# A change to a kernel

A Trainium2 kernel in raw Bass. Each change is traced through the code before it is run; then its result is given, and at the end why.

## The inputs

From the reference program:

~~~python
kernel_name = 'mk_seq_postln_d4_jaxref_r8_10c649'
~~~

The reference program's inputs, by name, type and shape:

~~~text
L0_attn_x: float32 [2, 512, 256]
L0_attn_wq: float32 [256, 256]
L0_attn_wk: float32 [256, 256]
L0_attn_wv: float32 [256, 256]
L0_attn_wu: float32 [256, 256]
L0_attn_wo: float32 [256, 256]
L0_ffn_Wg: float32 [8, 256, 256]
L0_ffn_Wu: float32 [8, 256, 256]
L0_ffn_Wd: float32 [8, 256, 256]
L0_ffn_Ga: float32 [2, 256, 64]
L0_ffn_Gb: float32 [2, 64, 256]
L0_ffn_Ua: float32 [2, 256, 64]
L0_ffn_Ub: float32 [2, 64, 256]
L0_ffn_Da: float32 [2, 256, 64]
L0_ffn_Db: float32 [2, 64, 256]
L0_ffn_Wr: float32 [256, 8]
L0_ffn_temperature: float32 [1]
L1_attn_w_q: float32 [256, 2048]
L1_attn_w_kv: float32 [256, 1024]
L1_attn_w_dense: float32 [2048, 256]
L1_ffn_wg: float32 [32, 256]
L1_ffn_w1: float32 [32, 256, 96]
L1_ffn_v1: float32 [32, 256, 96]
L1_ffn_w2: float32 [32, 96, 256]
L2_attn_W_kvD: float32 [64, 256]
L2_attn_W_qD: float32 [64, 256]
L2_attn_W_kU: float32 [128, 64]
L2_attn_W_vU: float32 [256, 64]
L2_attn_W_qU: float32 [128, 64]
L2_attn_W_rk: float32 [128, 256]
L2_attn_W_rq: float32 [128, 64]
L2_attn_W_o: float32 [256, 256]
L2_ffn_w_up_q: int32 [1024, 256]
L2_ffn_w_up_scale: float32 [1024, 4]
L2_ffn_b_up: float32 [1024]
L2_ffn_w_up_lora_a: float32 [256, 16]
L2_ffn_w_up_lora_b: float32 [16, 1024]
L2_ffn_w_down_q: int32 [256, 1024]
L2_ffn_w_down_scale: float32 [256, 16]
L2_ffn_b_down: float32 [256]
L2_ffn_w_down_lora_a: float32 [1024, 16]
L2_ffn_w_down_lora_b: float32 [16, 256]
L3_attn_Wq: float32 [256, 2048]
L3_attn_Wk: float32 [256, 2048]
L3_attn_Wv: float32 [256, 2048]
L3_attn_Wo: float32 [2048, 256]
L3_attn_lambda_q1: float32 [64]
L3_attn_lambda_k1: float32 [64]
L3_attn_lambda_q2: float32 [64]
L3_attn_lambda_k2: float32 [64]
L3_attn_gn_weight: float32 [2048]
L3_attn_gn_bias: float32 [2048]
L3_ffn_w1: float32 [704, 256]
L3_ffn_w2: float32 [704, 256]
L3_ffn_w3: float32 [256, 704]
~~~

## The kernel

This version passes the check below. Parts that the changes do not touch are left out, as marked.

~~~python
import math
from contextlib import ExitStack
import concourse.bass as bass
from concourse import mybir
P = 128
F32 = mybir.dt.float32
BF16 = mybir.dt.bfloat16
I32 = mybir.dt.int32
F32R = mybir.dt.float32r
ALU = mybir.AluOpType
ACT = mybir.ActivationFunctionType
AX = mybir.AxisListType
D = 256
NT = 8
T = NT * P
DC = D // P
BATCH = 2
SEQ = T // BATCH
HALF = 512
QT = SEQ // P
# ... lines 21 to 25 left out
class Steps:
    def __init__(self, sem, base=0):
        self.sem, self.base, self.n = sem, base, 0
    def add(self, instruction):
# ... lines 30 to 34 left out
    def do(self, eng, instruction):
        self.add(instruction)
        self.wait(eng)
# ... lines 38 to 51 left out
    def sb(self, name, shape, dt=F32):
        return self.stack.enter_context(self.nc.sbuf_tensor(f"{self.name}_{name}", shape, dt))
    def sem(self, name):
        return self.nc.alloc_semaphore(f"{self.name}_{name}")
def product3(nc, out, stationary, moving, start, stop):
    (s_hi, s_lo), (m_hi, m_lo) = stationary, moving
    nc.tensor.matmul(out, s_hi, m_hi, start=start, stop=False)
    nc.tensor.matmul(out, s_hi, m_lo, start=False, stop=False)
    return nc.tensor.matmul(out, s_lo, m_hi, start=False, stop=stop)
# ... lines 61 to 70 left out
def keep_busy(nc, env, bank, n):
    for _ in range(n):
        nc.tensor.matmul(bank, env.identb[:], env.blank[:], start=True, stop=True)
class Closing:
    def __init__(self, nc, env, name, st, out, whole, acc, acc_ready, first_bank=0):
        self.nc, self.env, self.out, self.whole, self.acc, self.acc_ready = nc, env, out, whole, acc, acc_ready
        self.bank = env.bank[first_bank:first_bank + 4]
# ... lines 78 to 82 left out
        self.added, self.summed, self.aggregated, self.rooted = (st.sem(n) for n in ("added", "summed", "aggregated", "rooted"))
        self.inverted, self.shifted, self.normed, self.normed_act = (st.sem(n) for n in ("inverted", "shifted", "normed", "normed_act"))
# ... lines 85 to 87 left out
    def vector(self, dve):
        nc, env, x_tok = self.nc, self.env, self.env.x_tok
        for half in range(2):
            for t in range(4 * half, 4 * half + 5):
                if t < 4 * half + 4:
                    self.acc_ready(dve, t)
                    nc.vector.tensor_tensor(x_tok[:, t, :], self.acc(t), x_tok[:, t, :], ALU.add).then_inc(self.added, 1)
                if t > 4 * half:
                    dve.wait_ge(self.added, t)
                    nc.vector.bn_stats(self.stats[:, t - 1, :], x_tok[:, t - 1, :]).then_inc(self.summed, 1)
            dve.wait_ge(self.summed, 4 * half + 4)
            for t in range(4 * half, 4 * half + 4):
                nc.vector.bn_aggr(self.moments[:, t, :], self.stats[:, t, :]).then_inc(self.aggregated, 1)
        for half in range(2):
            tiles = slice(4 * half, 4 * half + 4)
            dve.wait_ge(self.rooted, half + 1)
            nc.vector.reciprocal(self.rstd[:, tiles], self.deviation[:, tiles]).then_inc(self.inverted, 1)
            dve.wait_ge(self.inverted, half + 1)
            nc.vector.scalar_tensor_tensor(self.shift[:, tiles], self.moments[:, tiles, 0], -1.0, self.rstd[:, tiles], ALU.mult,
                                           ALU.mult).then_inc(self.shifted, 1)
            for t in range(4 * half, 4 * half + 2):
                nc.vector.tensor_scalar(x_tok[:, t, :], x_tok[:, t, :], self.moments[:, t, 0:1], self.rstd[:, t:t + 1],
                                        ALU.subtract, ALU.mult).then_inc(self.normed, 1)
        if self.out is None:
            for half in range(2):
                cols = slice(half * HALF, (half + 1) * HALF)
                if self.whole:
                    dve.wait_ge(self.transposed, 2 * half + 2)
                    nc.vector.tensor_copy(env.x_feat[:, 1, cols], self.bank[2 * half + 1]).then_inc(self.whole_copied, 1)
                for c in range(DC):
                    dve.wait_ge(self.high_copied, 2 * half + c + 1)
                    nc.vector.tensor_tensor(env.x_lo[:, c, cols], env.x_feat[:, c, cols] if self.whole else self.bank[2 * half + c],
                                            env.x_hi[:, c, cols].bitcast(F32), ALU.subtract).then_inc(self.low_made, 1)
    def scalar(self, act):
        nc, env, x_tok = self.nc, self.env, self.env.x_tok
        for half in range(2):
            tiles = slice(4 * half, 4 * half + 4)
            act.wait_ge(self.aggregated, 4 * half + 4)
            nc.scalar.activation(self.deviation[:, tiles], self.moments[:, tiles, 1], ACT.Sqrt, bias=env.eps[:]).then_inc(self.rooted, 1)
        for half in range(2):
            act.wait_ge(self.shifted, half + 1)
            for t in range(4 * half + 2, 4 * half + 4):
                nc.scalar.activation(x_tok[:, t, :], x_tok[:, t, :], ACT.Identity, scale=self.rstd[:, t:t + 1],
                                     bias=self.shift[:, t:t + 1]).then_inc(self.normed_act, 1)
        if self.out is None:
            for half in range(2):
                cols = slice(half * HALF, (half + 1) * HALF)
                if self.whole:
                    act.wait_ge(self.transposed, 2 * half + 1)
                    nc.scalar.activation(env.x_feat[:, 0, cols], self.bank[2 * half], ACT.Copy).then_inc(self.feat_copied, 1)
                    act.wait_ge(self.feat_copied, half + 1)
                for c in range(DC):
                    if not self.whole:
                        act.wait_ge(self.transposed, 2 * half + c + 1)
                    elif c == 1:
                        act.wait_ge(self.whole_copied, half + 1)
                    nc.scalar.activation(env.x_hi[:, c, cols], env.x_feat[:, c, cols] if self.whole else self.bank[2 * half + c],
                                         ACT.Copy).then_inc(self.high_copied, 1)
    def tensor(self, pe, waiting=True):
        if self.out is None:
            if waiting:
                pe.wait_ge(self.added, 2)
                keep_busy(self.nc, self.env, self.bank[0], 10)
            for half in range(2):
                pe.wait_ge(self.normed, 2 * half + 2)
                pe.wait_ge(self.normed_act, 2 * half + 2)
                for c in range(DC):
                    for i in range(4):
                        last = self.nc.tensor.transpose(self.bank[2 * half + c][:, i * P:(i + 1) * P],
                                                        self.env.x_tok[:, 4 * half + i, c * P:(c + 1) * P], self.env.ident[:])
                    last.then_inc(self.transposed, 1)
            if waiting:
                keep_busy(self.nc, self.env, self.env.bank[7], 8)
    def sync(self, sp):
        if self.out is not None:
            for half in range(2):
                sp.wait_ge(self.normed, 2 * half + 2)
                sp.wait_ge(self.normed_act, 2 * half + 2)
                sp.dma_start(self.out[half * HALF:(half + 1) * HALF, :].rearrange("(t p) d -> p t d", p=P),
                             self.env.x_tok[:, 4 * half:4 * half + 4, :]).then_inc(self.stored, 16)
            sp.wait_ge(self.stored, 32)
def finish_layer(nc, env, name, nk, hidden, w, out=None, exact_w=False, whole=True, nxt=None):
    bank = env.bank
    SLOTS = min(nk, 4)
    with Stage(nc, name) as st:
        h_hi, h_lo = (st.sb(f"h_{n}", [P, SLOTS, T], F32R) for n in ("hi", "lo"))
        if not exact_w:
            w_hi, w_lo = (st.sb(f"w_{n}", [P, SLOTS, D], F32R) for n in ("hi", "lo"))
        h_high, w_high, h_split, w_split, used = (st.sem(n) for n in ("h_high", "w_high", "h_split", "w_split", "used"))
        projected = st.sem("projected")
        close = Closing(nc, env, name, st, out, whole, lambda t: bank[t][:, 0:D], lambda eng, t: eng.wait_ge(projected, t + 1))
        half_cols = lambda half: slice(half * HALF, (half + 1) * HALF)
        block = st.stack.enter_context(nc.Block())
        def wait_slot(eng, k):
            if k >= SLOTS:
                eng.wait_ge(used, k - SLOTS + 1)
        @block.tensor
        def _(pe):
            def product(k, t):
                tok, slot, start, stop = slice(t * P, (t + 1) * P), k % SLOTS, k == 0, k == nk - 1
# ... lines 188 to 203 left out
            for t in range(NT):
# ... lines 205 to 208 left out
                mm.then_inc(projected, 1)
            close.tensor(pe)
        @block.gpsimd
        def _(pool):
            if not exact_w:
                for k in range(nk):
                    pool.wait_ge(w_high, k + 1)
                    wait_slot(pool, k)
                    nc.gpsimd.tensor_tensor(w_lo[:, k % SLOTS], w[:, k, :], w_hi[:, k % SLOTS].bitcast(F32),
                                            ALU.subtract).then_inc(w_split, 1)
        @block.vector
        def _(dve):
            for k in range(nk):
                wait_slot(dve, k)
                for half in range(2):
                    dve.wait_ge(h_high, 2 * k + half + 1)
                    nc.vector.tensor_tensor(h_lo[:, k % SLOTS, half_cols(half)], hidden[:, k, half_cols(half)],
                                            h_hi[:, k % SLOTS, half_cols(half)].bitcast(F32), ALU.subtract).then_inc(h_split, 1)
            close.vector(dve)
        @block.scalar
        def _(act):
            for k in range(nk):
# ... lines 231 to 233 left out
                for half in range(2):
                    nc.scalar.activation(h_hi[:, k % SLOTS, half_cols(half)], hidden[:, k, half_cols(half)], ACT.Copy).then_inc(h_high, 1)
# ... lines 236 to 245 left out
        self.nc, self.env, self.name = nc, env, name
# ... lines 247 to 253 left out
        self.sem = {n: nc.alloc_semaphore(f"{self.name}_{n}") for n in self.SEMS}
# ... lines 255 to 270 left out
        sp.dma_start(t["before"][:], src["const_before"]).then_inc(self.sem["small_loaded"], 16)
# ... lines 272 to 279 left out
class GroupedPrefetch(Prefetch):
    HPG, HD, GROUPS = 4, 128, 4
    SHAPES = {"wq_g": ([P, DC, HPG * HD], F32), "wk_g": ([P, DC, HD], F32), "wv_g": ([P, DC, HD], F32),
              "wq_hi": ([P, DC, HPG * HD], F32R), "wq_lo": ([P, DC, HPG * HD], F32R),
              "wk_hi": ([P, DC, HD], F32R), "wk_lo": ([P, DC, HD], F32R), "zeros": ([P, 1, 1], F32)}
    SEMS = ("w_loaded", "zeroed", "w_rounded", "w_split")
    def load(self, sp, g=0):
# ... lines 287 to 289 left out
        sp.dma_start(self.t["wq_g"][:], wq[:, :, bass.ts(g, self.HPG * self.HD)]).then_inc(loaded, 16)
        sp.dma_start(self.t["wk_g"][:], wkv[:, :, bass.ts(g, self.HD)]).then_inc(loaded, 16)
        sp.dma_start(self.t["wv_g"][:], wkv[:, :, self.GROUPS * self.HD:][:, :, bass.ts(g, self.HD)]).then_inc(loaded, 16)
    def split(self, pool, g=0):
# ... lines 294 to 298 left out
        for n in "kq":
            raw = t[f"w{n}_g"]
            nc.gpsimd.tensor_tensor(t[f"w{n}_hi"][:], raw[:], t["zeros"][:].to_broadcast([P, DC, raw.shape[2]]), ALU.add).then_inc(rounded, 1)
        for i, n in enumerate("kq"):
            pool.wait_ge(rounded, g * 2 + (i + 1))
            nc.gpsimd.tensor_tensor(t[f"w{n}_lo"][:], t[f"w{n}_g"][:], t[f"w{n}_hi"][:].bitcast(F32), ALU.subtract).then_inc(self.sem["w_split"], 1)
    def split_part(self, pool, g, i):
        nc, t, rounded = self.nc, self.t, self.sem["w_rounded"]
        n = "kq"[i % 2]
        raw, high, low = (t[f"w{n}_{part}"] for part in ("g", "hi", "lo"))
        if i == 0:
            pool.wait_ge(self.sem["w_loaded"], g * 48 + 48)
        if i < 2:
            nc.gpsimd.tensor_tensor(high[:], raw[:], t["zeros"][:].to_broadcast([P, DC, raw.shape[2]]), ALU.add).then_inc(rounded, 1)
        else:
            pool.wait_ge(rounded, g * 2 + (i - 1))
            nc.gpsimd.tensor_tensor(low[:], raw[:], high[:].bitcast(F32), ALU.subtract).then_inc(self.sem["w_split"], 1)
# ... lines 316 to 329 left out
class LatentPrefetch(Prefetch):
    L = 64
# ... lines 332 to 356 left out
class LatentContext(Prefetch):
    SHAPES = {"ctx": ([P, DC, T], F32), "wo_t": ([P, DC, D], F32)}
class DifferentialPrefetch(Prefetch):
    HD = 128
    SHAPES = {"w": ([P, 2, 3, DC, HD], F32), "w_hi": ([P, 2, 2, DC, HD], F32R), "w_lo": ([P, 2, 2, DC, HD], F32R),
              "zeros": ([P, 1, 1], F32)}
    SEMS = ("w_loaded0", "w_loaded1", "zeroed", "w_rounded", "w_split")
    def load_head(self, sp, h, slot):
        for j, n in enumerate("kqv"):
            sp.dma_start(self.t["w"][:, slot, j], self.env.src[f"L3_attn_W{n}"].rearrange("(c p) e -> p c e", p=P)[:, :, bass.ts(h, self.HD)]
# ... lines 367 to 370 left out
    def split_head(self, pool, head, slot, loaded):
# ... lines 372 to 374 left out
        nc.gpsimd.tensor_tensor(wide(t["w_hi"][:, slot]), wide(t["w"][:, slot, 0:2]), t["zeros"][:].to_broadcast([P, 2 * DC, self.HD]),
                                ALU.add).then_inc(self.sem["w_rounded"], 1)
        pool.wait_ge(self.sem["w_rounded"], head + 1)
        nc.gpsimd.tensor_tensor(t["w_lo"][:, slot], t["w"][:, slot, 0:2], t["w_hi"][:, slot].bitcast(F32),
                                ALU.subtract).then_inc(self.sem["w_split"], 1)
# ... lines 380 to 395 left out
            sp.dma_start(nat[0:LAST, HC - 1, :], w[(HC - 1) * P:H, :]).then_inc(loaded, 16)
        sp.dma_start(self.t["w3_nat"][:], self.env.src["L3_ffn_w3"].rearrange("(c p) h -> p c h", p=P)).then_inc(self.sem["w_loaded2"], 16)
def linear_attention(nc, env, pre, nxt):
    bank, x_tok, ident, src = env.bank, env.x_tok, env.ident, env.src
    HEADS, HD = 16, 16
    names = ["L0_attn_wq", "L0_attn_wk", "L0_attn_wv", "L0_attn_wu", "L0_attn_wo"]
# ... lines 402 to 415 stand in the diff
        causal_f32 = st.sb("causal_f32", [P, P])
        with ExitStack() as inner:
            sem = lambda n: nc.alloc_semaphore(f"linatt_{n}")
            x_loaded = sem("x_loaded")
# ... lines 420 to 426 stand in the diff
            q_read = sem("q_read")
            kv_made = sem("kv_made")
            kv_read = sem("kv_read")
            u_made = sem("u_made")
            u_read = sem("u_read")
# ... lines 432 to 446 stand in the diff
                sp.dma_start(x_tok[:], src["L0_attn_x"].rearrange("b (t p) d -> p (b t) d", p=P)).then_inc(x_loaded, 16)
                for i, n in enumerate(names):
# ... lines 449 to 454 stand in the diff
                pool.dma_start(causal_f32[:], src["const_causal"]).then_inc(const_loaded, 16)
                pool.dma_start(env.head_mask[:], src["const_head_mask"]).then_inc(const_loaded, 16)
                nc.gpsimd.memset(env.blank[:], 0.0)
                nc.gpsimd.memset(env.eps[:], LN_EPS).then_inc(const_made, 1)
# ... lines 459 to 464 stand in the diff
                pe.wait_ge(const_loaded, 48)
                pe.wait_ge(x_loaded, 16)
                job = 0
                for c in range(DC):
                    for half in range(2):
                        for i in range(4):
                            last = nc.tensor.transpose(bank[job % 4][:, i * P:(i + 1) * P],
                                                       x_tok[:, 4 * half + i, c * P:(c + 1) * P], ident[:])
                        last.then_inc(transposed, 1)
                        job += 1
                for c, first in w_jobs:
                    pe.wait_ge(w_loaded[first // 2], 32)
                    pe.wait_ge(t_low_made, job - 3)
                    for i in range(4):
                        w, e = first + i // 2, i % 2
                        last = nc.tensor.transpose(bank[job % 4][:, i * P:(i + 1) * P],
                                                   w_nat[:, w, e, c * P:(c + 1) * P], ident[:])
                    last.then_inc(transposed, 1)
                    job += 1
                pe.wait_ge(w_loaded[2], 16)
                pe.wait_ge(t_low_made, job - 3)
                for i in range(4):
                    last = nc.tensor.transpose(bank[job % 4][:, i * P:(i + 1) * P],
                                               w_nat[:, 4, i % 2, (i // 2) * P:(i // 2 + 1) * P], ident[:])
# ... lines 489 to 495 stand in the diff
                    m, half = j // 2, j % 2
                    if j >= 2:
                        pe.wait_ge(q_read, j - 1)
                    for c in range(DC):
                        last = product3(nc, bank[j % 2][:], w_parts(c, slice(m * P, (m + 1) * P)),
                                        x_parts(c, slice(half * HALF, (half + 1) * HALF)), start=c == 0, stop=c == 1)
                    last.then_inc(q_made, 1)
                for t in range(NT):
                    if t >= 2:
                        pe.wait_ge(kv_read, t - 1)
                        pe.wait_ge(u_read, t - 1)
                    for c in range(DC):
                        last = product3(nc, bank[2 + t % 2][:], x_parts(c, slice(t * P, (t + 1) * P)),
                                        w_parts(c, slice(D, 3 * D)), start=c == 0, stop=c == 1)
                    last.then_inc(kv_made, 1)
                    for c in range(DC):
                        last = product3(nc, bank[4 + t % 2][:, 0:D], x_parts(c, slice(t * P, (t + 1) * P)),
# ... lines 513 to 516 left out
                    for c in range(DC):
                        for i in range(QT):
                            t = b * QT + i
                            last = nc.tensor.matmul(bank[6][:, (2 * b + c) * P:(2 * b + c + 1) * P],
                                                    k_tok[:, t, c * P:(c + 1) * P], v_tok[:, t, c * P:(c + 1) * P],
                                                    start=i == 0, stop=i == QT - 1)
                last.then_inc(outer_made, 1)
# ... lines 524 to 542 stand in the diff
                for c in range(DC):
                    for half in range(2):
                        act.wait_ge(transposed, job + 1)
                        nc.scalar.activation(env.x_hi[:, c, half * HALF:(half + 1) * HALF], bank[job % 4][:],
                                             ACT.Copy).then_inc(t_copied_act, 1)
                        job += 1
                for c, first in w_jobs:
                    act.wait_ge(transposed, job + 1)
                    nc.scalar.activation(w_hi[:, c, first * D:(first + 2) * D], bank[job % 4][:],
# ... lines 552 to 559 stand in the diff
                    nc.scalar.activation(q_feat[:, m, half * HALF:(half + 1) * HALF], bank[j % 2][:], ACT.Relu,
                                         scale=0.25).then_inc(q_read, 1)
# ... lines 562 to 577 stand in the diff
                parts = [(env.x_hi, env.x_lo, c, slice(half * HALF, (half + 1) * HALF)) for c in range(DC) for half in range(2)]
                parts += [(w_hi, w_lo, c, slice(first * D, (first + 2) * D)) for c, first in w_jobs]
# ... lines 580 to 585 stand in the diff
                    nc.vector.tensor_copy(v_tok[:, t, :], bank[2 + t % 2][:, D:2 * D]).then_inc(kv_read, 1)
                dve.wait_ge(outer_made, 1)
                nc.vector.tensor_tensor(kv[:].rearrange("p b c e -> p (b c) e"),
# ... lines 589 to 617 stand in the diff
    steps.do(dve, nc.vector.tensor_copy(parts[:, :, :, 1], rest))
    steps.do(dve, nc.vector.tensor_tensor(rest, rest, parts[:, :, :, 1], ALU.subtract))
    nc.vector.tensor_copy(parts[:, :, :, 2], rest).then_inc(made, 1)
class GatedExperts:
    LAG = 3
    def __init__(self, nc, env, st, name, ch, groups, load_inc, wb_slots, scaled_slots, w_nat=None, w_loaded=None):
        self.nc, self.env, self.CH, self.K, self.groups, self.load_inc = nc, env, ch, 2 * ch, groups, load_inc
# ... lines 625 to 629 left out
        self.gate = st.sb("gate", [P, 2, HALF])
        self.scaled = st.sb("scaled", [P, scaled_slots, T])
        self.wb = st.sb("wb", [P, wb_slots, T])
        self.h_hi = st.sb("h_hi", [P, 2, T], F32R)
        self.h_lo = st.sb("h_lo", [P, 2, T], F32R)
        self.d_hi = st.sb("d_hi", [P, 2, D], F32R)
        self.d_lo = st.sb("d_lo", [P, 2, D], F32R)
        self.zeros = st.sb("zeros", [P, HALF], BF16)
# ... lines 638 to 642 left out
        self.gate_read, self.mult, self.weighted = st.sem("gate_read"), st.sem("mult"), st.sem("weighted")
        self.h_high, self.h_split, self.d_high, self.d_split = (st.sem(n) for n in ("h_high", "h_split", "d_high", "d_split"))
        self.used, self.acc_made = st.sem("used"), st.sem("acc_made")
        self.acc = lambda t: env.bank[4 + t // 2][:, t % 2 * D:(t % 2 + 1) * D]
        self.close = Closing(nc, env, name, st, None, True, self.acc, lambda eng, t: eng.wait_ge(self.acc_made, t // 2 + 1))
    def turns(self, eng, turn):
# ... lines 649 to 651 left out
        with eng.Fori(1, n - 1) as i:
# ... lines 653 to 660 left out
    def wait_weights(self, eng, i, q):
        slot = q // self.CH % 2
        eng.wait_ge(self.w_loaded[slot], i * self.load_inc + (q // self.K + 1) * self.load_inc)
# ... lines 664 to 669 left out
    def split_low(self, dve, k, i, q):
# ... lines 671 to 673 left out
        self.nc.vector.tensor_tensor(self.w_lo[:, q % 2], self.weights(q), self.w_hi[:, q % 2].bitcast(F32),
                                     ALU.subtract).then_inc(self.w_split, 1)
    def hidden_high(self, act, k, q):
# ... lines 677 to 679 left out
        self.nc.scalar.activation(self.h_hi[:, q % 2], self.scaled[:, q % self.scaled_slots], ACT.Copy).then_inc(self.h_high, 1)
# ... lines 681 to 684 left out
    def down_low(self, pool, k, q, down_w):
# ... lines 686 to 688 left out
        self.nc.gpsimd.tensor_tensor(self.d_lo[:, q % 2:q % 2 + 1], down_w(k), self.d_hi[:, q % 2:q % 2 + 1].bitcast(F32),
                                     ALU.subtract).then_inc(self.d_split, 1)
    def hidden_low(self, dve, k, q):
# ... lines 692 to 694 left out
        self.nc.vector.tensor_tensor(self.h_lo[:, q % 2], self.scaled[:, q % self.scaled_slots], self.h_hi[:, q % 2].bitcast(F32),
                                     ALU.subtract).then_inc(self.h_split, 1)
    def scalar_program(self, act, down_w, after):
        def turn(k, i, q, last):
            for half in range(2):
# ... lines 700 to 702 left out
                self.nc.scalar.activation(self.gate[:, half, :], self.env.bank[2 * half], ACT.Silu).then_inc(self.gate_read, 1)
# ... lines 704 to 715 left out
        self.close.scalar(act)
    def vector_program(self, dve, between, clear=True):
        def turn(k, i, q, last):
            for half in range(2):
# ... lines 720 to 723 left out
                self.nc.vector.tensor_tensor(self.scaled[:, q % self.scaled_slots, half * HALF:(half + 1) * HALF], self.gate[:, half, :],
# ... lines 725 to 753 left out
        nc, env = self.nc, self.env
# ... lines 755 to 797 left out
def golden_experts(nc, env, pre, nxt):
    bank, x_feat, ident, src = env.bank, env.x_feat, env.ident, env.src
# ... lines 800 to 804 left out
    with Stage(nc, "golden") as st:
        w_router, temperature, before, lora_a, lora_b = (pre.t[n] for n in ("w_router", "temperature", "before", "lora_a", "lora_b"))
# ... lines 807 to 812 left out
        b_hi, b_lo = (st.sb(f"b_{n}", [P, 3, NL, D], F32R) for n in ("hi", "lo"))
# ... lines 814 to 827 left out
        sem = lambda n: nc.alloc_semaphore(f"golden_{n}")
# ... lines 829 to 873 left out
        def _(pool):
# ... lines 875 to 878 left out
            nc.gpsimd.tensor_tensor(b_lo[:], lora_b[:], b_hi[:].bitcast(F32), ALU.subtract).then_inc(b_low, 1)
# ... lines 880 to 927 left out
        def _(act):
            act.wait_ge(vec, 1)
            act.wait_ge(logits_made, 1)
            nc.scalar.activation(inh[:].rearrange("p t e -> p (t e)"), bank[4][:, 0:NT * E], ACT.Sigmoid,
                                 scale=inv_temp[:]).then_inc(inhibited, 1)
# ... lines 933 to 1023 left out
def grouped_attention(nc, env, pre, nxt):
    bank, x_feat, src = env.bank, env.x_feat, env.src
    HEADS, GROUPS, HD = 16, 4, 128
    HPG = HEADS // GROUPS
# ... lines 1028 to 1030 left out
    with Stage(nc, "gqa") as st:
# ... lines 1032 to 1036 left out
        with Stage(nc, "gqa_att") as at:
            q_hi, q_lo = (at.sb(f"q_{n}", [P, HPG, T], F32R) for n in ("hi", "lo"))
            k_hi, k_lo = (at.sb(f"k_{n}", [P, T], F32R) for n in ("hi", "lo"))
            v_hi, v_lo = (at.sb(f"v_{n}", [P, NT, HD], F32R) for n in ("hi", "lo"))
            PACKED = QT * (QT + 1) // 2 * P
            probs = at.sb("probs", [P, 2, PACKED])
            pt_hi, pt_lo = (at.sb(f"pt_{n}", [P, PACKED], F32R) for n in ("hi", "lo"))
# ... lines 1044 to 1053 left out
            inverted, probs_ready = sem("inverted"), sem("probs_ready")
# ... lines 1055 to 1188 left out
            def _(dve):
# ... lines 1190 to 1199 left out
                def lower_projection(g, j):
                    kind, h, half = jobs[j]
                    cols, tiles = slice(half * HALF, (half + 1) * HALF), slice(4 * half, 4 * half + 4)
# ... lines 1203 to 1238 left out
def top8_experts(nc, env, pre, nxt):
    bank, x_feat, ident, src = env.bank, env.x_feat, env.ident, env.src
    E, F = 32, 96
    EG = 4
    GROUPS = E // EG
# ... lines 1244 to 1369 left out
def latent_attention(nc, env, pre, nxt):
    bank, x_feat, ident, src = env.bank, env.x_feat, env.ident, env.src
    HEADS, HD, L = 16, 16, 64
# ... lines 1373 to 1386 left out
    with Stage(nc, "mla") as st:
        wo_t, ctx = nxt.t["wo_t"], nxt.t["ctx"]
        with Stage(nc, "mla_att") as at:
# ... lines 1390 to 1394 left out
            table = at.sb("table", [P, 1])
# ... lines 1396 to 1398 left out
            parts = at.sb("parts", [P, 2, 2, 2, T], F32R)
# ... lines 1400 to 1419 left out
            ctx_made, ctx_read, inverted = at.sem("ctx_made"), at.sem("ctx_read"), at.sem("inverted")
# ... lines 1421 to 1424 left out
            half_cols = lambda half: slice(half * HALF, (half + 1) * HALF)
# ... lines 1426 to 1568 left out
            def _(act):
# ... lines 1570 to 1575 left out
                for half in range(2):
                    act.wait_ge(latent_made, half + 1)
                    nc.scalar.activation(latent[:, half * HALF:(half + 1) * HALF], bank[4 + half], ACT.Copy,
                                         scale=latent_scale[:]).then_inc(latent_read, 1)
# ... lines 1580 to 1615 left out
            def _(dve):
# ... lines 1617 to 1653 left out
                def invert(p, chunks):
                    if p:
                        dve.wait_ge(ctx_read, p)
                    dve.wait_ge(ctx_made, p + 1)
                    for i in chunks:
                        nc.vector.reciprocal(inv[:, i * P:(i + 1) * P], bank[6][:, i * P:(i + 1) * P]).then_inc(inverted, 1)
# ... lines 1660 to 1680 left out
def four_bit_ffn(nc, env, pre, nxt):
    bank, x_tok, ident, src = env.bank, env.x_tok, env.ident, env.src
# ... lines 1683 to 1685 left out
    ctx, wo_t = pre.t["ctx"], pre.t["wo_t"]
    with Stage(nc, "q4") as st:
        down_t = st.sb("down_t", [P, HC, D])
        hidden = st.sb("hidden", [P, HC, T])
        with Stage(nc, "q4_up") as up:
            ctx_hi, ctx_lo = (up.sb(f"ctx_{n}", [P, DC, T], F32R) for n in ("hi", "lo"))
            wo_hi, wo_lo = (up.sb(f"wo_{n}", [P, DC, D], F32R) for n in ("hi", "lo"))
            zeros = up.sb("zeros", [P, HALF], BF16)
            up_hi, up_lo = (up.sb(f"up_{n}", [P, DC, H], F32R) for n in ("hi", "lo"))
# ... lines 1695 to 1711 left out
            cleared, ctx_high, wo_high, ctx_split, wo_split, projected = (
# ... lines 1713 to 1716 left out
            acc = lambda t: bank[4 + t // 2][:, t % 2 * D:(t % 2 + 1) * D]
            close = Closing(nc, env, "fin4", up, None, False, acc, lambda eng, t: eng.wait_ge(projected, t // 2 + 1), first_bank=4)
# ... lines 1719 to 1754 left out
            def _(pe):
# ... lines 1756 to 1778 left out
                for t in range(NT):
                    tok = slice(t * P, (t + 1) * P)
# ... lines 1781 to 1874 left out
def differential_attention(nc, env, pre, nxt):
    bank, psum, x_feat, ident, src = env.bank, env.psum, env.x_feat, env.ident, env.src
    HEADS, DH = 16, 64
    HD = 2 * DH
    LAMBDA_INIT = 0.8
# ... lines 1880 to 1882 left out
    with Stage(nc, "diff") as st:
# ... lines 1884 to 1889 left out
        with Stage(nc, "diff_att") as at:
# ... lines 1891 to 1896 left out
            wv_hi, wv_lo = (at.sb(f"wv_{n}", [P, DC, 2 * HD], F32R) for n in ("hi", "lo"))
# ... lines 1898 to 1914 left out
            inverted, ratioed, mixed_made = sem("inverted"), sem("ratioed"), sem("mixed_made")
# ... lines 1916 to 2219 left out
        with Stage(nc, "diff_norm") as no:
            w_hi, w_lo = (no.sb(f"w_{n}", [P, HEADS, D], F32R) for n in ("hi", "lo"))
            h_hi, h_lo = (no.sb(f"h_{n}", [P, 2, T], F32R) for n in ("hi", "lo"))
# ... lines 2223 to 2225 left out
            shift_hi, shift_lo = (no.sb(f"shift_{n}", [P, D], F32R) for n in ("hi", "lo"))
# ... lines 2227 to 2231 left out
            table = no.sb("table", [P, 1])
            gn_made, gn_read, vec, rooted, normed = (no.sem(n) for n in ("gn_made", "gn_read", "vec", "spread_rooted", "head_normed"))
# ... lines 2234 to 2237 left out
            acc = lambda t: bank[4 + t // 2][:, t % 2 * D:(t % 2 + 1) * D]
            close = Closing(nc, env, "fin6", no, env.out if env.last == 7 else None, False, acc,
# ... lines 2240 to 2300 left out
            def _(pe):
# ... lines 2302 to 2307 left out
                def transposes(h):
                    pe.wait_ge(normed, h + 1)
                    for half in range(2):
                        n = 2 * h + half
                        if half:
                            pe.wait_ge(normed_act, h + 1)
                        if n >= 4:
                            pe.wait_ge(h_low, n - 3)
                        elif n == 3:
                            pe.wait_ge(gn_read, 1)
                        for k in range(4):
                            last = nc.tensor.transpose(bank[n % 4][:, k * P:(k + 1) * P], ctx_tok[:, 4 * half + k, h, :], ident[:])
                        last.then_inc(feat_made, 1)
                def product(h, t):
                    tok = slice(t * P, (t + 1) * P)
# ... lines 2323 to 2344 left out
            def _(act):
# ... lines 2346 to 2349 left out
                nc.scalar.activation(gn[:].rearrange("p i h -> p (i h)"), bank[3][:, 0:2 * HEADS], ACT.Copy,
                                     scale=1.0 - LAMBDA_INIT).then_inc(gn_read, 1)
# ... lines 2352 to 2354 left out
                def normalise(h):
                    for t in ACT_TILES:
                        n = h * NT + t
                        last = nc.scalar.activation(ctx_tok[:, t, h, :], ctx_tok[:, t, h, :], ACT.Identity,
                                                    scale=var[:, n:n + 1], bias=spread[:, n:n + 1])
# ... lines 2360 to 2385 left out
def ternary_ffn(nc, env, pre, nxt):
    bank, ident, src = env.bank, env.ident, env.src
# ... lines 2388 to 2391 left out
    with Stage(nc, "tern") as st:
# ... lines 2393 to 2397 left out
        gate = st.sb("gate", [P, 2, HALF])
# ... lines 2399 to 2402 left out
        with ExitStack() as inner:
            sem = lambda n: inner.enter_context(nc.semaphore(f"tern_{n}"))
            filled, cleared, summed, total_made, vec, quantised = (sem(n) for n in ("filled", "cleared", "summed", "total_made", "vec", "quantised"))
            w_made, w_read, summed_act = sem("w_made"), sem("w_read"), sem("summed_act")
            x1_made, x2_made, gated, multiplied = sem("x1_made"), sem("x2_made"), sem("gated"), sem("multiplied")
# ... lines 2408 to 2519 left out
def program(nc, src, out, last=8):
    env = Env()
    env.golden = (1.0 / math.e, 0.5 - math.log(4.0 / 3.0), 0.5)
    env.src, env.out, env.last = src, out.rearrange("b s d -> (b s) d"), last
    with ExitStack() as keep:
        sb = lambda n, shape, dt=F32: keep.enter_context(nc.sbuf_tensor(n, shape, dt))
        env.x_tok = sb("x_tok", [P, NT, D])
        env.x_feat = sb("x_feat", [P, DC, T])
        env.x_hi = sb("x_hi", [P, DC, T], F32R)
        env.x_lo = sb("x_lo", [P, DC, T], F32R)
        env.ident = sb("ident", [P, P])
        env.head_mask = sb("head_mask", [P, P])
        env.identb = sb("identb", [P, P], BF16)
        env.causal = sb("causal", [P, P], BF16)
        env.eps = sb("eps", [P, 1])
        env.blank = sb("blank", [P, HALF], BF16)
        env.psum = keep.enter_context(nc.psum_tensor("psum", [P, 8, 512], F32))
        env.bank = [env.psum[:, i, :] for i in range(8)]
# ... lines 2538 to 2572 left out
def kernel(**inputs):
# ... lines 2574 to 2578 left out
    for name, a in {**inputs, **constants()}.items():
        arrays[f"in_{name}"] = np.ascontiguousarray(a)
        src[name] = nc.dram_tensor(f"in_{name}", a.shape, mybir.dt.from_np(arrays[f"in_{name}"].dtype),
# ... lines 2582 to 2586 left out
~~~

## The check

Each version is built for the chip and then run in the instruction-level simulator with its race detector on. The run must end, and the outputs must be finite and agree with the reference within bounds. A version can fail by a data race, a semaphore race, a deadlock, NaN or inf, wrong values, a read of memory that it has not written, or a refusal by the build. The simulator fills memory that was never written with NaN and refuses most reads of bytes that still belong to an earlier tile.

## Change 1, to the kernel above

~~~diff
--- before.py
+++ after.py
@@ -402,14 +402,15 @@
     with Stage(nc, "linatt") as st:
         w_nat = st.sb("w_nat", [P, 5, DC, D])
         w_hi, w_lo = (st.sb(f"w_{n}", [P, DC, 4 * D], F32R) for n in ("hi", "lo"))
-        wo_t = st.sb("wo_t", [P, DC, D])
+        wo_hi, wo_lo = (st.sb(f"wo_{n}", [P, DC, D], F32R) for n in ("hi", "lo"))
         q_feat = st.sb("q_feat", [P, DC, T])
         k_tok = st.sb("k_tok", [P, NT, D])
         v_tok = st.sb("v_tok", [P, NT, D])
         u_tok = st.sb("u_tok", [P, NT, D])
         o_tok = st.sb("o_tok", [P, NT, D])
         o_sq = st.sb("o_sq", [P, NT, D])
-        o_feat = st.sb("o_feat", [P, DC, T])
+        o_hi, o_lo = (st.sb(f"o_{n}", [P, DC, T], F32R) for n in ("hi", "lo"))
+        table = st.sb("table", [P, 1])
         kv = st.sb("kv", [P, BATCH, DC, P])
         norm = st.sb("norm", [P, NT * HEADS])
         rnorm = st.sb("rnorm", [P, NT * HEADS])
@@ -420,7 +421,7 @@
             const_loaded = sem("const_loaded")
             const_made = sem("const_made")
             w_loaded = [sem(f"w_loaded{i}") for i in range(3)]
-            transposed = sem("transposed")
+            transposed = sem("head_transposed")
             t_copied_act = sem("t_copied_act")
             t_low_made = sem("t_low_made")
             q_made = sem("q_made")
@@ -432,15 +433,24 @@
             outer_made = sem("outer_made")
             outer_read = sem("outer_read")
             o_made = sem("o_made")
-            o_read = sem("o_read")
             squared = sem("squared")
-            summed = sem("summed")
-            rooted = sem("rooted")
+            summed = sem("head_summed")
+            rooted = sem("head_rooted")
             scaled = sem("scaled")
             gated = sem("gated")
             vec = sem("vec")
             o_transposed = sem("o_transposed")
-            o_copied = sem("o_copied")
+            o_high, o_low = sem("o_high"), sem("o_low")
+            inverted, u_scaled, projected = sem("head_inverted"), sem("u_scaled"), sem("projected")
+            acc = lambda t: bank[4 + t // 2][:, t % 2 * D:(t % 2 + 1) * D]
+            close = Closing(nc, env, "fin0", st, env.out if env.last == 1 else None, True, acc,
+                            lambda eng, t: eng.wait_ge(projected, t // 2 + 1))
+            o_pair = lambda b: bank[b]
+            o_of = lambda t: bank[t // 2][:, t % 2 * D:(t % 2 + 1) * D]
+            of_heads = lambda a: a.rearrange("p (h e) -> p h e", e=HD)
+            rnorm_of = lambda t: rnorm[:, t * HEADS:(t + 1) * HEADS].unsqueeze(2).to_broadcast([P, HEADS, HD])
+            half_norm = lambda half: slice(half * QT * HEADS, (half + 1) * QT * HEADS)
+            half_cols = lambda half: slice(half * HALF, (half + 1) * HALF)
             block = inner.enter_context(nc.Block())
             @block.sync
             def _(sp):
@@ -449,6 +459,7 @@
                     sp.dma_start(w_nat[:, i], src[n].rearrange("(c p) d -> p c d", p=P)).then_inc(w_loaded[i // 2], 16)
                 if nxt:
                     nxt.load(sp)
+                close.sync(sp)
             @block.gpsimd
             def _(pool):
                 pool.dma_start(env.ident[:], src["const_ident"]).then_inc(const_loaded, 16)
@@ -459,6 +470,11 @@
                 pool.wait_ge(const_loaded, 48)
                 nc.gpsimd.tensor_copy(env.identb[:], env.ident[:]).then_inc(const_made, 1)
                 nc.gpsimd.tensor_copy(env.causal[:], causal_f32[:]).then_inc(const_made, 1)
+                pool.wait_ge(u_read, NT)
+                for half in range(2):
+                    pool.wait_ge(inverted, half + 1)
+                    for t in range(4 * half + 1, 4 * half + 4):
+                        nc.gpsimd.tensor_tensor(of_heads(u_tok[:, t, :]), of_heads(u_tok[:, t, :]), rnorm_of(t), ALU.mult).then_inc(u_scaled, 1)
             w_jobs = [(c, 2 * pair) for pair in range(2) for c in range(DC)]
             @block.tensor
             def _(pe):
@@ -489,7 +505,7 @@
                 last.then_inc(transposed, 1)
                 job += 1
                 pe.wait_ge(t_copied_act, job)
-                pe.wait_ge(t_low_made, job - 1)
+                pe.wait_ge(t_low_made, job)
                 x_parts = lambda c, cols: (env.x_hi[:, c, cols], env.x_lo[:, c, cols])
                 w_parts = lambda c, cols: (w_hi[:, c, cols], w_lo[:, c, cols])
                 for j in range(4):
@@ -524,19 +540,37 @@
                 pe.wait_ge(outer_read, 1)
                 pe.wait_ge(q_read, 4)
                 for t in range(NT):
-                    if t >= 2:
-                        pe.wait_ge(o_read, t - 1)
                     for c in range(DC):
-                        last = nc.tensor.matmul(bank[t % 2][:, c * P:(c + 1) * P], q_feat[:, c, t * P:(t + 1) * P],
+                        last = nc.tensor.matmul(o_of(t)[:, c * P:(c + 1) * P], q_feat[:, c, t * P:(t + 1) * P],
                                                 kv[:, t // QT, c, :], start=True, stop=True)
-                    last.then_inc(o_made, 1)
-                for j in range(4):
-                    half, c = j // 2, j % 2
+                    if t % 2:
+                        last.then_inc(o_made, 1)
+                pe.wait_ge(u_read, NT)
+                keep_busy(nc, env, bank[7], 10)
+                for b in range(4, 8):
+                    nc.tensor.matmul(bank[b], env.identb[:], env.blank[:], start=True, stop=False)
+                def transposes(half):
                     pe.wait_ge(gated, 4 * half + 4)
-                    for i in range(4):
-                        last = nc.tensor.transpose(bank[2 + j][:, i * P:(i + 1) * P],
-                                                   o_tok[:, 4 * half + i, c * P:(c + 1) * P], ident[:])
-                    last.then_inc(o_transposed, 1)
+                    for c in range(DC):
+                        for i in range(4):
+                            last = nc.tensor.transpose(bank[2 * half + c][:, i * P:(i + 1) * P],
+                                                       o_tok[:, 4 * half + i, c * P:(c + 1) * P], ident[:])
+                        last.then_inc(o_transposed, 1)
+                def products(tiles):
+                    pe.wait_ge(o_low, 2 * (tiles[0] // 4) + 2)
+                    for t in tiles:
+                        tok = slice(t * P, (t + 1) * P)
+                        for c in range(DC):
+                            last = product3(nc, acc(t), (o_hi[:, c, tok], o_lo[:, c, tok]), (wo_hi[:, c], wo_lo[:, c]), start=False,
+                                            stop=t % 2 == 1 and c == DC - 1)
+                        if t % 2:
+                            last.then_inc(projected, 1)
+                transposes(0)
+                products((0, 1))
+                transposes(1)
+                products((2, 3))
+                products((4, 5, 6, 7))
+                close.tensor(pe)
             @block.scalar
             def _(act):
                 job = 0
@@ -552,8 +586,7 @@
                                          ACT.Copy).then_inc(t_copied_act, 1)
                     job += 1
                 act.wait_ge(transposed, job + 1)
-                nc.scalar.activation(wo_t[:], bank[job % 4][:].rearrange("p (c e) -> p c e", c=DC),
-                                     ACT.Copy).then_inc(t_copied_act, 1)
+                nc.scalar.activation(wo_hi[:].rearrange("p c e -> p (c e)"), bank[job % 4][:], ACT.Copy).then_inc(t_copied_act, 1)
                 for j in range(4):
                     m, half = j // 2, j % 2
                     act.wait_ge(q_made, j + 1)
@@ -562,16 +595,24 @@
                 for t in range(NT):
                     act.wait_ge(u_made, t + 1)
                     nc.scalar.activation(u_tok[:, t, :], bank[4 + t % 2][:, 0:D], ACT.Silu).then_inc(u_read, 1)
-                for t in range(NT):
-                    act.wait_ge(o_read, t + 1)
-                    nc.scalar.activation(o_sq[:, t, :], o_tok[:, t, :], ACT.Square).then_inc(squared, 1)
-                act.wait_ge(summed, NT)
-                nc.scalar.activation(norm[:], norm[:], ACT.Sqrt, scale=1.0 / HD).then_inc(rooted, 1)
-                for j in range(4):
-                    half, c = j // 2, j % 2
-                    act.wait_ge(o_transposed, j + 1)
-                    nc.scalar.activation(o_feat[:, c, half * HALF:(half + 1) * HALF], bank[2 + j][:],
-                                         ACT.Copy).then_inc(o_copied, 1)
+                act.wait_ge(const_made, 1)
+                nc.scalar.activation(table[:], env.eps[:], ACT.Sqrt)
+                def square(b):
+                    act.wait_ge(o_made, b + 1)
+                    nc.scalar.activation(o_sq[:, 2 * b:2 * b + 2, :].rearrange("p t d -> p (t d)"), o_pair(b), ACT.Square).then_inc(squared, 1)
+                def root(half):
+                    act.wait_ge(summed, 2 * half + 2)
+                    nc.scalar.activation(norm[:, half_norm(half)], norm[:, half_norm(half)], ACT.Sqrt, scale=1.0 / HD).then_inc(rooted, 1)
+                for b in range(3):
+                    square(b)
+                root(0)
+                square(3)
+                root(1)
+                for half in range(2):
+                    for c in range(DC):
+                        act.wait_ge(o_transposed, 2 * half + c + 1)
+                        nc.scalar.activation(o_hi[:, c, half_cols(half)], bank[2 * half + c], ACT.Copy).then_inc(o_high, 1)
+                close.scalar(act)
             @block.vector
             def _(dve):
                 dve.wait_ge(const_made, 1)
@@ -580,6 +621,10 @@
                 for job, (hi, lo, c, cols) in enumerate(parts):
                     dve.wait_ge(t_copied_act, job + 1)
                     nc.vector.tensor_tensor(lo[:, c, cols], bank[job % 4], hi[:, c, cols].bitcast(F32), ALU.subtract).then_inc(t_low_made, 1)
+                job = len(parts)
+                dve.wait_ge(t_copied_act, job + 1)
+                nc.vector.tensor_tensor(wo_lo[:].rearrange("p c e -> p (c e)"), bank[job % 4],
+                                        wo_hi[:].bitcast(F32).rearrange("p c e -> p (c e)"), ALU.subtract).then_inc(t_low_made, 1)
                 for t in range(NT):
                     dve.wait_ge(kv_made, t + 1)
                     nc.vector.tensor_scalar(k_tok[:, t, :], bank[2 + t % 2][:, 0:D], 0.0, 0.25, ALU.max, ALU.mult)
@@ -589,29 +634,45 @@
                                         bank[6][:].rearrange("p (g e) -> p g e", g=4),
                                         env.head_mask[:].unsqueeze(1).to_broadcast([P, 4, P]),
                                         ALU.mult).then_inc(outer_read, 1)
-                for t in range(NT + 1):
-                    if t < NT:
-                        dve.wait_ge(o_made, t + 1)
-                        nc.vector.tensor_copy(o_tok[:, t, :], bank[t % 2][:, 0:D]).then_inc(o_read, 1)
-                    if t > 0:
-                        dve.wait_ge(squared, t)
-                        nc.vector.tensor_reduce(norm[:, (t - 1) * HEADS:t * HEADS],
-                                                o_sq[:, t - 1, :].rearrange("p (h e) -> p h e", e=HD), AX.X,
-                                                ALU.add).then_inc(summed, 1)
+                def sums(b):
+                    dve.wait_ge(squared, b + 1)
+                    nc.vector.tensor_reduce(norm[:, b * 2 * HEADS:(b + 1) * 2 * HEADS],
+                                            o_sq[:, 2 * b:2 * b + 2, :].rearrange("p t (h e) -> p (t h) e", e=HD), AX.X,
+                                            ALU.add).then_inc(summed, 1)
                 steps = Steps(vec)
-                dve.wait_ge(rooted, 1)
-                steps.do(dve, nc.vector.tensor_scalar(norm[:], norm[:], 1e-12, None, ALU.max))
-                steps.do(dve, nc.vector.reciprocal(rnorm[:], norm[:]))
+                def invert(half):
+                    dve.wait_ge(rooted, half + 1)
+                    steps.do(dve, nc.vector.tensor_scalar(norm[:, half_norm(half)], norm[:, half_norm(half)], 1e-12, None, ALU.max))
+                    nc.vector.reciprocal(rnorm[:, half_norm(half)], norm[:, half_norm(half)]).then_inc(inverted, 1)
+                def gate_first(half):
+                    t = 4 * half
+                    dve.wait_ge(inverted, half + 1)
+                    nc.vector.tensor_tensor(of_heads(o_tok[:, t, :]), of_heads(o_of(t)), rnorm_of(t), ALU.mult).then_inc(scaled, 1)
+                    dve.wait_ge(scaled, half + 1)
+                    nc.vector.tensor_tensor(o_tok[:, t, :], o_tok[:, t, :], u_tok[:, t, :], ALU.mult).then_inc(gated, 1)
+                def gate(t):
+                    dve.wait_ge(u_scaled, t // 4 * 3 + t % 4)
+                    nc.vector.tensor_tensor(o_tok[:, t, :], o_of(t), u_tok[:, t, :], ALU.mult).then_inc(gated, 1)
+                def lower(half):
+                    for c in range(DC):
+                        dve.wait_ge(o_high, 2 * half + c + 1)
+                        nc.vector.tensor_tensor(o_lo[:, c, half_cols(half)], bank[2 * half + c], o_hi[:, c, half_cols(half)].bitcast(F32),
+                                                ALU.subtract).then_inc(o_low, 1)
+                for b in range(3):
+                    sums(b)
+                invert(0)
+                sums(3)
                 dve.wait_ge(u_read, NT)
-                for t in range(NT + 1):
-                    if t < NT:
-                        heads = o_tok[:, t, :].rearrange("p (h e) -> p h e", e=HD)
-                        nc.vector.tensor_tensor(heads, heads, rnorm[:, t * HEADS:(t + 1) * HEADS].unsqueeze(2).to_broadcast([P, HEADS, HD]),
-                                                ALU.mult).then_inc(scaled, 1)
-                    if t > 0:
-                        dve.wait_ge(scaled, t)
-                        nc.vector.tensor_tensor(o_tok[:, t - 1, :], o_tok[:, t - 1, :], u_tok[:, t - 1, :], ALU.mult).then_inc(gated, 1)
-        finish_layer(nc, env, "fin0", DC, o_feat, wo_t, out=env.out if env.last == 1 else None)
+                gate_first(0)
+                for t in (1, 2, 3):
+                    gate(t)
+                invert(1)
+                gate_first(1)
+                lower(0)
+                for t in (5, 6, 7):
+                    gate(t)
+                lower(1)
+                close.vector(dve)
 def split_in_three(steps, dve, nc, parts, value, rest, made):
     steps.do(dve, nc.vector.tensor_copy(parts[:, :, :, 0], value))
     steps.do(dve, nc.vector.tensor_tensor(rest, value, parts[:, :, :, 0], ALU.subtract))
~~~

### Trace

1. Hunks, in order.
- Buffers: `wo_t` becomes `wo_hi`/`wo_lo`, `o_feat` becomes `o_hi`/`o_lo`, both F32R; `table` is new.
- Semaphores: several are renamed `head_*`; `o_read` and `o_copied` go; `o_high`, `o_low`, `head_inverted`, `u_scaled` and `projected` come. A `Closing` is built in stage `linatt`, with `acc` in banks 4 to 7.
- Sync: `close.sync(sp)`. Pool: multiplies six tiles of `u_tok` by `rnorm`.
- PE: `t_low_made` is awaited at `job`; o matmuls fill banks 0 to 3; `keep_busy` runs on bank 7; banks 4 to 7 are cleared; transposes and products follow, then `close.tensor`.
- ACT: `wo_hi` copy, Sqrt preload into `table`, squares per bank, roots per half, `o_high` copies, `close.scalar`.
- DVE: `wo_lo`, sums per bank, invert, gate, lower, `close.vector`. The `finish_layer` call goes.

2. wo split. The jobs are x 0 to 3, w 4 to 7 and wo 8, so wo sits in bank 0. ACT increments `t_copied_act` to 9. DVE has `len(parts)` = 8, waits for 9, reads bank 0 and makes `t_low_made` 9. PE then has `job` = 9 and waits for 9 on both. The first q product overwrites bank 0 only after that. Closed by `pe.wait_ge(t_low_made, job)`.

3. Removing `o_read`: do the o matmuls overwrite live data? Tiles 0 and 1 go to bank 0, 2 and 3 to bank 1, 6 and 7 to bank 3, each written once. Banks 0 and 1 last held q, released by `pe.wait_ge(q_read, 4)`. Banks 2 and 3 held kv; `pe.wait_ge(outer_read, 1)` follows DVE's `outer_made` wait, which comes after all its kv reads in queue order. DVE copies `v_tok` out of PSUM, and the outer multiply is issued behind those copies. `o_made` rises once per pair: 1, 2, 3, 4. `square(b)` waits for `b + 1`, so ACT opens bank b after both of its tiles.

4. Normalisation counts. `sums(0..2)` wait for `squared` 1, 2, 3; `root(0)` waits for `summed` 2 and `root(1)` for 4. `square(3)` comes after `root(0)`, which needs only sums 0 and 1. DVE reaches `invert(0)` after sums 0 to 2 and needs `rooted` 1. No cycle. Half 0 of `norm` is columns 0 to 63 and half 1 is 64 to 127. `steps.do` waits between max and reciprocal.

5. Pool scaling. Pool waits for `u_read` 8, then `inverted` 1, and scales tiles 1, 2, 3 (`u_scaled` 1 to 3); after `inverted` 2 it scales 5, 6, 7 (4 to 6). DVE's `t // 4 * 3 + t % 4` gives 1 for t = 1, 3 for t = 3, 4 for t = 5, 6 for t = 7. All operands are SBUF, so Pool touches no PSUM. Tiles 0 and 4 are scaled by DVE from `o_of(t)`, with a wait on `scaled` between the dependent instructions. `gated` is 4 after tile 3 and 8 after tile 7.

6. PE, ACT and DVE rotation. `transposes(0)` needs `gated` 4 and overwrites banks 0 and 1, already read by the square and the gates. ACT makes `o_high` 1, 2; `lower(0)` makes `o_low` 1, 2; `products((0, 1))` waits for 2. `transposes(1)` needs `gated` 8, which DVE reaches after `lower(0)`; that waits only on `transposes(0)`. Then `o_low` 4 comes from `lower(1)`. No cycle. On bank collisions, ACT copies bank 1 while DVE lowers bank 0; each DVE read follows ACT's copy of the same bank.

7. Accumulation in banks 4 to 7. Two token tiles share a bank. One `start=True` matmul of the blank over 512 columns opens each bank, and the products use `start=False`. The Trainium skill's PSUM page says a `first_mm` clears the whole bank's written bits, so a single opening per bank is a sound form. Old contents: banks 4 and 5 are released by `pe.wait_ge(u_read, NT)`, bank 6 by `outer_read`. Values add to zero.

8. New operands of those openings. `keep_busy` issues `nc.tensor.matmul(bank, env.identb[:], env.blank[:], start=True, stop=True)`, so PE now reads `env.identb` and `env.blank` inside the linatt block. Who writes them? Pool issues `nc.gpsimd.memset(env.blank[:], 0.0)`, then the eps memset with `const_made` 1, then `pool.wait_ge(const_loaded, 48)`, then `nc.gpsimd.tensor_copy(env.identb[:], env.ident[:]).then_inc(const_made, 1)`. The identity copy is therefore `const_made` 2.
Does PE wait for 2? Its printed waits before that `keep_busy` are `const_loaded`, `x_loaded`, `w_loaded`, `t_low_made`, `t_copied_act`, `q_read`, `kv_read`, `u_read` and `outer_read`. `const_loaded` 48 covers the DMAs, not the copy that starts after them. Lines 513 to 516 are left out; they must hold the rest of the u product, its `u_made` increment and the loop that binds `b`, which leaves little room.

9. Is there an indirect order? `kv_read` and `outer_read` come from DVE, whose sole wait on this counter is `dve.wait_ge(const_made, 1)`, at its start; that covers the eps memset and not the copy. `u_read` comes from ACT, whose `act.wait_ge(const_made, 1)` stands after the u loop and also asks only for 1. Pool's other new increment, `u_scaled`, follows the copy, but it reaches PE only through `gated`, after `keep_busy` and the bank openings. Formerly the first such matmul on the printed path was in `finish_layer`, after this block. So the write of `identb` and PE's read have no ordering chain. In time the copy runs long before, so values would be right, but nothing orders the two.

10. Remaining places. `Closing` in `linatt` takes semaphore names such as `linatt_summed`, and the `head_` renames avoid those clashes. `close.tensor` writes bank 0 after `added` 2, and banks 0 to 3 were read before `o_low` 4, awaited by the last products. The ACT preload reads `eps`, covered by `const_made` 1. The closing `keep_busy` is ordered after Pool's copy through `u_scaled` and `gated`.

11. Weighing: the counts, banks and accumulation close. The unordered read of `env.identb` by `keep_busy(nc, env, bank[7], 10)`, against Pool's copy at `const_made` 2, stays open on every schedule. The forecast is a data race reported on `identb`; the remaining doubt is a wait hidden in the four left-out lines.

Verdict before the run: it fails with a data race (chance of passing: 14 in 100).

### Result

The version failed with a data race.

~~~text
RaceCondition: Single-core race (core 0)
READ(identb) without proper synchronization with prior op WRITE(identb) which is Pool instruction #10, but this READ is only synchronized with Pool instructions through #9.
Prior Instruction I-85 :  PL TensorCopy wait:S[linatt_const_loaded]>=48 out=[dt.bfloat16@identb_set:[[128, 128], [1, 128]]] in=[dt.float32@ident_set:[[128, 128], [1, 128]]]  update:S[linatt_const_made]++1
Current Instruction I-318 :  PE Matmult wait:S[linatt_u_read]>=8 out=[dt.float32@psum_set+3584:[[4096, 128], [1, 512]]] in=[dt.bfloat16@blank_set:[[512, 128], [1, 512]], dt.bfloat16@identb_set:[[128, 128], [1, 128]]] start_tensor_calc=True stop_tensor_calc=True tile_size=(128, 128) tile_position=(0, 0) 
~~~

## Trying a fix

Steps 8 and 9 found this fault: Pool instruction #10, I-85, is the `identb` copy and carries the second `const_made` increment. PE's I-318 is the first `keep_busy` matmul, ordered only through Pool #9; `linatt_u_read` 8 does not cover the copy. PE needs a wait for `const_made` 2 there.

~~~diff
--- before.py
+++ after.py
@@ -547,4 +547,5 @@
                         last.then_inc(o_made, 1)
                 pe.wait_ge(u_read, NT)
+                pe.wait_ge(const_made, 2)
                 keep_busy(nc, env, bank[7], 10)
                 for b in range(4, 8):
~~~

Count 2 is reached only when the `identb` copy is complete, and the earlier memsets of `blank` and `eps` are covered too. The four bank openings and the matmuls of `close.tensor` follow on PE. Pool needs only `const_loaded` to reach 2, so no cycle arises; its third increment comes later in the same queue and is safe. The remaining risk is a second fault, hidden so far, in the later rotation or in `Closing`. Chance of passing: 88 in 100.

The patched version passed the check.

The run confirms that the patched version passes, with `pe.wait_ge(const_made, 2)` in front of `keep_busy(nc, env, bank[7], 10)`; it was not run on a chip. The patch cures the fault: it adds just the order that the read of `identb` needs, and gives up no part of the change. The four bank openings and `close.tensor` come later in PE's program, so no other printed place needs mending.

## Why change 1 failed

The rule that decides the case comes from the message and from the Trainium skill's architecture page: engines run independently, and only a semaphore chain orders one engine's write before another's read. A wait for an earlier count of the same semaphore does not reach the later write.

In the passing kernel the first printed use of `identb` by PE came in `finish_layer`, in a later block; likely that boundary protected it.

On a chip the missing order is real, but the copy would have to lag PE's projections and o matmuls. Stale finite bits times a zero `blank` give zero; NaN or inf bits would not. Harm is possible, not run.

The trace in hindsight. The forecast of the trace was right. Steps 8 and 9 decided it, and both hold: one counted the increment that belongs to the write, the other closed the indirect paths. The doubt about a wait hidden in the four left-out lines is settled: none there orders the copy. Step 9's remark that the copy runs long before was a guess about time, not run.

To carry over. When a change moves a matmul that reads a constant into the block that makes the constant, check that some wait on the reader's chain reaches the increment of that very write, or one that is ordered after its completion, since a wait for an earlier count of the same semaphore does not cover it.
